# A change to a kernel

A Trainium2 kernel in Tile for eight cores. Each change is traced through the code before it is run; then its result is given, and at the end why.

## The reference

~~~python
import numpy as np
import jax
import jax.numpy as jnp
def _softmax(x, axis=-1):
    return jax.nn.softmax(x, axis=axis)
def _gelu(x):
    return jax.nn.gelu(x, approximate=True)
def _silu(x):
    return jax.nn.silu(x)
def _sigmoid(x):
    return jax.nn.sigmoid(x)
def _layernorm(x, axis=-1, eps=1e-05):
    m = jnp.mean(x, axis=axis, keepdims=True)
    v = jnp.var(x, axis=axis, keepdims=True)
    return (x - m) / jnp.sqrt(v + eps)
def _scatter_add(tgt, idx, src, axis=0):
    return tgt.at[idx].add(src)
def _segment_sum(src, seg, n):
    return jax.ops.segment_sum(src, seg, n)
kernel_name = 'mk_recurrent_d1_jaxref_r4_cca3bb'
def setup_float32(seed: int=0):
    np.random.seed(seed)
    _w = jnp.asarray
    def _L0_attn_setup():
        import jax, jax.numpy as jnp
        import numpy as np
        BATCH, SEQ, D_MODEL, N_HEADS, D_HEAD = (2, 512, 512, 16, 128)
        ATTN_SCALE = np.sqrt(D_HEAD).astype(np.float32)
        IGNORE = jnp.float32(-100000.0)
        key = jax.random.key(0)
        ks = jax.random.split(key, 5)
        init = 1.0 / np.sqrt(D_MODEL)
        return {'x': jax.random.normal(ks[0], (BATCH, SEQ, D_MODEL), jnp.float32), 'W_Q': jax.random.normal(ks[1], (N_HEADS, D_MODEL, D_HEAD), jnp.float32) * init, 'W_K': jax.random.normal(ks[2], (N_HEADS, D_MODEL, D_HEAD), jnp.float32) * init, 'W_V': jax.random.normal(ks[3], (N_HEADS, D_MODEL, D_HEAD), jnp.float32) * init, 'W_O': jax.random.normal(ks[4], (N_HEADS, D_HEAD, D_MODEL), jnp.float32) * init, 'b_Q': jnp.zeros((N_HEADS, D_HEAD), jnp.float32), 'b_K': jnp.zeros((N_HEADS, D_HEAD), jnp.float32), 'b_V': jnp.zeros((N_HEADS, D_HEAD), jnp.float32), 'b_O': jnp.zeros((D_MODEL,), jnp.float32)}
    _L0_attn_in = _L0_attn_setup()
    def _L0_ffn_setup():
        import jax, jax.numpy as jnp
        import numpy as np
        HIDDEN = 512
        INTER = 1408
        B, S = (2, 512)
        def _ternary(key, shape):
            return jax.random.randint(key, shape, -1, 2).astype(jnp.float32)
        key = jax.random.key(0)
        ks = jax.random.split(key, 7)
        x = jax.random.normal(ks[0], (B, S, HIDDEN), dtype=jnp.float32)
        gate_w = _ternary(ks[1], (INTER, HIDDEN))
        up_w = _ternary(ks[2], (INTER, HIDDEN))
        down_w = _ternary(ks[3], (HIDDEN, INTER))
        gate_s = jax.random.uniform(ks[4], (INTER,), minval=0.01, maxval=0.1, dtype=jnp.float32)
        up_s = jax.random.uniform(ks[5], (INTER,), minval=0.01, maxval=0.1, dtype=jnp.float32)
        down_s = jax.random.uniform(ks[6], (HIDDEN,), minval=0.01, maxval=0.1, dtype=jnp.float32)
        return {'x': x, 'gate_w': gate_w, 'up_w': up_w, 'down_w': down_w, 'gate_s': gate_s, 'up_s': up_s, 'down_s': down_s}
    _L0_ffn_in = _L0_ffn_setup()
    _d = {'L0_attn_x': _L0_attn_in['x'], 'L0_attn_W_Q': _L0_attn_in['W_Q'], 'L0_attn_W_K': _L0_attn_in['W_K'], 'L0_attn_W_V': _L0_attn_in['W_V'], 'L0_attn_W_O': _L0_attn_in['W_O'], 'L0_attn_b_Q': _L0_attn_in['b_Q'], 'L0_attn_b_K': _L0_attn_in['b_K'], 'L0_attn_b_V': _L0_attn_in['b_V'], 'L0_attn_b_O': _L0_attn_in['b_O'], 'L0_ffn_gate_w': _L0_ffn_in['gate_w'], 'L0_ffn_up_w': _L0_ffn_in['up_w'], 'L0_ffn_down_w': _L0_ffn_in['down_w'], 'L0_ffn_gate_s': _L0_ffn_in['gate_s'], 'L0_ffn_up_s': _L0_ffn_in['up_s'], 'L0_ffn_down_s': _L0_ffn_in['down_s']}
    _x0 = _d['L0_attn_x']
    _d['L0_attn_x'] = jax.random.normal(jax.random.fold_in(jax.random.key(0), 1), (4, 512, 512), dtype=_x0.dtype)
    del _x0
    return _d
def reference_float32(L0_attn_x, L0_attn_W_Q, L0_attn_W_K, L0_attn_W_V, L0_attn_W_O, L0_attn_b_Q, L0_attn_b_K, L0_attn_b_V, L0_attn_b_O, L0_ffn_gate_w, L0_ffn_up_w, L0_ffn_down_w, L0_ffn_gate_s, L0_ffn_up_s, L0_ffn_down_s):
    def _L0_attn_ref(x, W_Q, W_K, W_V, W_O, b_Q, b_K, b_V, b_O):
        import jax, jax.numpy as jnp
        import numpy as np
        BATCH, SEQ, D_MODEL, N_HEADS, D_HEAD = (2, 512, 512, 16, 128)
        ATTN_SCALE = np.sqrt(D_HEAD).astype(np.float32)
        IGNORE = jnp.float32(-100000.0)
        q = jnp.einsum('bpd,hde->bphe', x, W_Q) + b_Q
        k = jnp.einsum('bpd,hde->bphe', x, W_K) + b_K
        v = jnp.einsum('bpd,hde->bphe', x, W_V) + b_V
        scores = jnp.einsum('bqhe,bkhe->bhqk', q, k) / ATTN_SCALE
        S = x.shape[1]
        causal = jnp.tril(jnp.ones((S, S), bool))
        scores = jnp.where(causal, scores, IGNORE)
        attn = jax.nn.softmax(scores, axis=-1)
        z = jnp.einsum('bkhe,bhqk->bqhe', v, attn)
        out = jnp.einsum('bqhe,hed->bqd', z, W_O) + b_O
        return out
    def _L0_ffn_ref(x, gate_w, up_w, down_w, gate_s, up_s, down_s):
        import jax, jax.numpy as jnp
        import numpy as np
        HIDDEN = 512
        INTER = 1408
        B, S = (2, 512)
        def _ternary(key, shape):
            return jax.random.randint(key, shape, -1, 2).astype(jnp.float32)
        b, s, h = x.shape
        xf = x.reshape(b * s, h)
        g = jnp.einsum('th,ih->ti', xf, gate_w) * gate_s
        u = jnp.einsum('th,ih->ti', xf, up_w) * up_s
        hdn = jax.nn.silu(g) * u
        out = jnp.einsum('ti,hi->th', hdn, down_w) * down_s
        return out.reshape(b, s, -1)
    x = L0_attn_x
    xn = _layernorm(x, axis=-1)
    s = _L0_attn_ref(xn, L0_attn_W_Q, L0_attn_W_K, L0_attn_W_V, L0_attn_W_O, L0_attn_b_Q, L0_attn_b_K, L0_attn_b_V, L0_attn_b_O)
    g = _silu(_L0_ffn_ref(xn, L0_ffn_gate_w, L0_ffn_up_w, L0_ffn_down_w, L0_ffn_gate_s, L0_ffn_up_s, L0_ffn_down_s))
    x = x + s * g
    return x
_drawn_inputs = setup_float32
def setup_float32(seed=0):
    import zlib
    import numpy as np
    out = dict(_drawn_inputs(seed))
    spreads = {'L0_attn_b_Q': (0.0, 0.315),
     'L0_attn_b_K': (0.0, 0.8),
     'L0_attn_b_V': (0.0, 0.1),
     'L0_attn_b_O': (0.0, 0.1)}
    factors = {}
    for name, (base, spread) in spreads.items():
        noise = np.random.default_rng([zlib.crc32(name.encode()), seed]).standard_normal(out[name].shape)
        drawn = base * np.exp(spread * noise) if base else spread * noise
        out[name] = jnp.asarray(drawn.astype(out[name].dtype))
    for name, factor in factors.items():
        out[name] = (out[name] * factor).astype(out[name].dtype)
    return out
def setup_inputs():
    return {k: jnp.asarray(v).astype(jnp.bfloat16) for k, v in setup_float32(0).items()}
def reference(**inputs):
    out = reference_float32(**{k: v.astype(jnp.float32) for k, v in inputs.items()})
    return jax.tree.map(lambda v: v.astype(jnp.bfloat16), out)
~~~

## The kernel

This version passes the check below.

~~~python
import math
import concourse.bass as bass
import concourse.libnrt as libnrt
from concourse import mybir
from concourse.masks import make_identity
from concourse.replica_groups import get_dma_mask_from_physical
AF = mybir.ActivationFunctionType
ALU = mybir.AluOpType
AX = mybir.AxisListType
ET = mybir.EngineType
BF = mybir.dt.bfloat16
F32 = mybir.dt.float32
ALL = ("core_a", "core_b", "hbm")
NH = 8
NI = 176
NC_I = 11
SC = 1.0 / math.sqrt(128.0)
LO, HI = 1e-25, 1e20
def input_shard_spec():
    return {
        "L0_attn_x": (("core_a", "core_b"), None, None),
        "L0_attn_W_Q": ("hbm", None, None),
        "L0_attn_W_K": ("hbm", None, None),
        "L0_attn_W_V": ("hbm", None, None),
        "L0_attn_W_O": ("hbm", None, None),
        "L0_attn_b_Q": ("hbm", None),
        "L0_attn_b_K": ("hbm", None),
        "L0_attn_b_V": ("hbm", None),
        "L0_ffn_gate_w": (ALL, None),
        "L0_ffn_up_w": (ALL, None),
        "L0_ffn_down_w": (ALL, None),
        "L0_ffn_gate_s": (ALL,),
        "L0_ffn_up_s": (ALL,),
        "L0_ffn_down_s": (ALL,),
    }
def _target(arm, r):
    node = arm.pa.node_id
    lg = arm.logical - arm.logical % 8 + r
    pa = libnrt.PhysicalAddress.from_phys(libnrt.logical_to_physical_core_id(lg, node), node)
    return pa, get_dma_mask_from_physical(arm.pa.phys, pa.phys)
def _nbits(m):
    return bin(m).count("1")
def kernel(tc, ins, outs):
    nc = tc.nc
    I = {k[3:]: v for k, v in ins.items()}
    out = outs[0]
    x = I["attn_x"]
    with tc.sbuf_pool(name="const", bufs=1) as cp, tc.sbuf_pool(name="work", bufs=3) as wp, \
            tc.psum_pool(name="ps", bufs=2) as pp:
        x_sb = cp.tile([128, 4, 512], BF, name="x_sb")
        xm = cp.tile([128, 2, 512], BF, name="xm")
        vec = cp.tile([16, 128], BF, name="vec")
        gw = cp.tile([88, 2, 512], BF, name="gw")
        uw = cp.tile([88, 2, 512], BF, name="uw")
        raw = cp.tile([128, 2, 4, 176], BF, name="raw")
        gub = cp.tile([128, 2, 176], BF, name="gub")
        dw = cp.tile([64, 1408], BF, name="dw")
        fsc = cp.tile([64, 1], BF, name="fsc")
        fsf = cp.tile([64, 1], F32, name="fsf")
        WQ = cp.tile([128, NH, 512], BF, name="WQ")
        WK = cp.tile([128, NH, 512], BF, name="WK")
        WV = cp.tile([128, NH, 512], BF, name="WV")
        WO = cp.tile([128, NH, 512], BF, name="WO")
        bO = cp.tile([128, 512], BF, name="bO")
        mine = cp.tile([128, 2112], BF, name="mine")
        every = cp.tile([128, 8, 2112], BF, name="every")
        xn = cp.tile([128, 4, 512], BF, name="xn")
        xnT = cp.tile([128, 4, 512], BF, name="xnT")
        xnTm = cp.tile([128, 4, 256], BF, name="xnTm")
        bVb = cp.tile([128, NH, 128], BF, name="bVb")
        acc = cp.tile([128, 4, 512], F32, name="acc")
        sp = cp.tile([128, 4, 512], BF, name="sp")
        srecv = cp.tile([128, 2, 512], BF, name="srecv")
        stot = cp.tile([128, 2, 512], BF, name="stot")
        yg = cp.tile([128, 2, 512], BF, name="yg")
        gr = cp.tile([128, 8, 2, 512], BF, name="gr")
        for t, eng in ((0, nc.sync), (1, nc.scalar), (3, nc.sync), (2, nc.sync)):
            eng.dma_start(out=x_sb[:, t, :], in_=x[0, 128 * t:128 * t + 128, :])
        for w, wname in ((gw, "ffn_gate_w"), (uw, "ffn_up_w")):
            nc.sync.dma_start(out=w[:], in_=I[wname].rearrange("(a p) d -> p a d", a=2))
        def wload(dst, name, lo, hi):
            nc.sync.dma_start(out=dst[:, lo:hi, :],
                              in_=I[name][lo:hi].rearrange("h (p c) e -> p h (c e)", p=128))
        for lo, hi in ((0, 1), (1, 2), (2, 4), (4, 6), (6, 7), (7, 8)):
            wload(WQ, "attn_W_Q", lo, hi)
            wload(WK, "attn_W_K", lo, hi)
            wload(WV, "attn_W_V", lo, hi)
            if lo == 0:
                for k, bname in enumerate(("attn_b_Q", "attn_b_K")):
                    nc.sync.dma_start(out=vec[8 * k:8 * k + 8, :], in_=I[bname][:, :])
                nc.sync.dma_start(out=bVb[:], in_=I["attn_b_V"].rearrange("(o h) e -> o h e", o=1).broadcast_to([128, NH, 128]))
                for k, sname in enumerate(("ffn_gate_s", "ffn_up_s")):
                    nc.sync.dma_start(out=gub[:, k, :],
                                      in_=I[sname].rearrange("(o i) -> o i", o=1).broadcast_to([128, 176]))
            if lo == 1:
                nc.sync.dma_start(out=dw[:], in_=I["ffn_down_w"][:, :])
            if lo in (0, 1, 2, 6):
                lo, hi = (4, 8) if lo == 6 else (lo, hi)
                nc.sync.dma_start(out=WO[:, lo:hi, :], in_=I["attn_W_O"][lo:hi].rearrange("h e d -> e h d"))
        nc.sync.dma_start(out=bO[:], in_=I["attn_b_O"].rearrange("(o d) -> o d", o=1).broadcast_to([128, 512]))
        warm = cp.tile([128, 128], BF, name="warm")
        nc.vector.memset(warm[:], 0.0)
        tiny = cp.tile([128, 1], F32, name="tiny")
        nc.vector.memset(tiny[:], 1.0)
        mhalf = cp.tile([128, 1], F32, name="mhalf")
        nc.vector.memset(mhalf[:], -0.5)
        ident = cp.tile([128, 128], BF, name="ident")
        mv = cp.tile([128, 4, 2], F32, name="mv")
        rstd = cp.tile([128, 4], F32, name="rstd")
        ve = cp.tile([128, 1], F32, name="ve")
        nmean = cp.tile([128, 1], F32, name="nmean")
        bcol = cp.tile([128, 16], F32, name="bcol")
        stt = cp.tile([128, 3, 9], F32, name="stt")
        scr = cp.tile([128, 512], BF, name="scr")
        etiny = cp.tile([128, 2], F32, name="etiny")
        def warmup(n):
            pwm = pp.tile([128, 128], F32, name="z", bufs=1)
            for _ in range(n):
                nc.tensor.matmul(pwm[:], warm[:], warm[:], start=True, stop=True)
        def bn(t):
            nc.vector.bn_stats(stt[:, t, 0:6], x_sb[:, t, :])
        def aggr(t):
            nc.vector.bn_aggr(mv[:, t, :], stt[:, t, :])
        def rsq(t):
            var = mv[:, t, 1:2]
            if t == 3:
                nc.gpsimd.tensor_scalar(out=ve[:], in0=var, scalar1=1e-5, scalar2=None, op0=ALU.add)
                var = ve[:]
            nc.gpsimd.tensor_tensor(out=rstd[:, t:t + 1], in0=var, in1=mhalf[:], op=ALU.pow)
        def apply(t):
            nc.vector.tensor_scalar(out=xn[:, t, :], in0=x_sb[:, t, :], scalar1=mv[:, t, 0:1],
                                    scalar2=rstd[:, t:t + 1], op0=ALU.subtract, op1=ALU.mult)
        def act_mean(t):
            nc.scalar.activation(scr[:], x_sb[:, t, :], AF.Copy, scale=1.0 / 512, accum_out=mv[:, t, 0:1])
            nc.scalar.mul(nmean[:], mv[:, t, 0:1], -1.0 / math.sqrt(512.0))
        def act_var(t):
            nc.scalar.activation(scr[:], x_sb[:, t, :], AF.Square, bias=nmean[:], scale=1.0 / math.sqrt(512.0),
                                 accum_out=mv[:, t, 1:2])
        pxs = {}
        def xtr(t):
            px = pxs[t] = (pp.tile([128, 4, 128], BF, name="pt") if t in (0, 3) else
                           pp.tile([128, 4, 128], BF, name="z", bufs=1))
            xv = xn[:, t, :].rearrange("p (d c) -> p d c", c=4)
            for c in range(4):
                nc.tensor.transpose(px[:, c, :], xv[:, :, c], ident[:])
        def xev(t, eng):
            if t == 0:
                for c in (0, 2):
                    nc.scalar.copy(out=xnT[:, c:c + 2, 0:128], in_=pxs[t][:, c:c + 2, :])
                return
            (nc.vector.tensor_copy if eng == "v" else nc.scalar.copy)(out=xnT[:, :, 128 * t:128 * t + 128], in_=pxs[t][:])
        p0 = {}
        def proj0(t):
            lo, hi = 128 * t, 128 * t + 128
            for nm, W, cs in ((("q", WQ, (0, 1)), ("k", WK, (0, 1)), ("q", WQ, (2, 3)), ("k", WK, (2, 3)), ("v", WV, range(4)))
                              if t == 0 else (("q", WQ, range(4)), ("k", WK, range(4)), ("v", WV, range(4)))):
                if nm not in p0:
                    p0[nm] = pp.tile([128, 512], F32, name="s", bufs=3)
                for c in cs:
                    w, xx = W[:, 0, 128 * c:128 * c + 128], xnT[:, c, lo:hi]
                    if nm == "v":
                        w, xx = xx, w
                    nc.tensor.matmul(p0[nm][:, lo:hi], w, xx, start=c == 0, stop=c == 3)
        pgu = [pp.tile([128, 4, 256], BF, name="pj") for _ in range(2)]
        def gu_tr(k, a):
            wv = (gw, uw)[k][:, a, :].rearrange("p (d c) -> p d c", c=4)
            for c in range(4):
                nc.tensor.transpose(pgu[k][:, c, 88 * a:88 * a + 88], wv[:, :, c], ident[0:88, 0:88])
        def gu_ev(k):
            nc.scalar.copy(out=raw[:, k, :, :], in_=pgu[k][:, :, 0:176])
        def gu_scale(k):
            nc.gpsimd.tensor_tensor(out=mine[:, 704 * k:704 * k + 704].rearrange("p (c i) -> p c i", c=4),
                                    in0=raw[:, k, :, :], in1=gub[:, k, :].unsqueeze(1).broadcast_to([128, 4, 176]),
                                    op=ALU.mult)
        with tc.manual_schedule(engines={ET.PE, ET.DVE, ET.Activation, ET.Pool}):
            nc.scalar.activation(etiny[:, 0:1], tiny[:], AF.Exp)
            nc.vector.memset(stt[:, :, 6:8], 0.0)
            nc.vector.memset(stt[:, :, 8:9], 512 * 1e-5)
            make_identity(nc, ident[:])
            cap = cp.tile([128, 128], BF, name="cap")
            nc.gpsimd.memset(cap[:], 3e38)
            nc.gpsimd.affine_select(out=cap[:], in_=cap[:], pattern=[[1, 128]], compare_op=ALU.is_ge, fill=0.0,
                                    base=0, channel_multiplier=-1)
            warmup(36)
            act_mean(3)
            bn(0)
            aggr(0)
            rsq(0)
            bn(1)
            aggr(1)
            rsq(1)
            apply(0)
            act_var(3)
            rsq(3)
            gu_tr(0, 0)
            xtr(0)
            xev(0, "a")
            gu_tr(0, 1)
            gu_tr(1, 0)
            gu_tr(1, 1)
            apply(1)
            bn(2)
            aggr(2)
            rsq(2)
            mask = cp.tile([128, 512], BF, name="mask")
            nc.gpsimd.memset(mask[:], 0.0)
            nc.gpsimd.affine_select(out=mask[:, 384:512], in_=mask[:, 384:512], pattern=[[-1, 128]],
                                    compare_op=ALU.is_ge, fill=1e30, base=0, channel_multiplier=1)
            pid_p = nc.gpsimd.partition_id()
            half_p = pid_p % 2
            nc.gpsimd.dma_start(out=fsc[:], in_=I["ffn_down_s"].rearrange("(p a) -> p a", a=1))
            nc.gpsimd.dma_start(out=xm[:], in_=x[0, bass.ds(half_p * 256, 256), :].rearrange("(t p) d -> p t d", p=128))
            xtr(1)
            proj0(0)
            xev(1, "a")
            apply(3)
            xtr(3)
            proj0(1)
            xev(3, "a")
            gu_ev(0)
            gu_ev(1)
            apply(2)
            xtr(2)
            pv = pp.tile([128, 16], BF, name="pt")
            nc.tensor.transpose(pv[:], vec[:], ident[0:16, 0:16])
            xev(2, "v")
            proj0(3)
            nc.vector.tensor_scalar(out=bcol[:, 0:8], in0=pv[:, 0:8], scalar1=SC, scalar2=None, op0=ALU.mult)
            nc.vector.tensor_copy(out=bcol[:, 8:16], in_=pv[:, 8:16])
            proj0(2)
        def ffn_scale():
            gu_scale(0)
            gu_scale(1)
            nc.gpsimd.tensor_copy(out=fsf[:], in_=fsc[:])
            dv = dw[:].rearrange("p (r i) -> p r i", r=8)
            for lo, hi, i0, i1 in ((0, 1024, 0, 128), (1024, 1408, 128, 176)):
                nc.gpsimd.tensor_scalar(out=ds_[:, lo:hi].rearrange("p (r i) -> p r i", r=8), in0=dv[:, :, i0:i1],
                                        scalar1=fsf[:], scalar2=None, op0=ALU.mult)
        def ffn_down():
            pw = pp.tile([128, NC_I, 64], BF, name="pt")
            for c in range(NC_I):
                nc.tensor.transpose(pw[:, c, :], ds_[:, 128 * c:128 * c + 128], ident[0:64, 0:64])
            nc.scalar.copy(out=mine[:, 1408:2112].rearrange("p (c h) -> p c h", c=NC_I), in_=pw[:])
        ds_ = cp.tile([64, 1408], BF, name="ds_")
        ffn_scale()
        with tc.collective(replica_groups=[list(range(8))], shared_outs=[every[:], srecv[:], gr[:]], sems=5) as cc:
            sW, sS, sA, sB, sC = cc.sems
            ev = every
            left = cp.tile([128, 2, 4, 384], BF, name="left")
            ones = cp.tile([128, 1], BF, name="ones")
            nc.gpsimd.memset(ones[:], 1.0)
            ri = cp.tile([128, 4 * NH], F32, name="ri")
            TOFF = (0, 512, 896, 1152)
            st_ = {h: {} for h in range(NH)}
            def proj_q(h):
                pq = pp.tile([128, 512], F32, name="pj")
                for c in range(4):
                    nc.tensor.matmul(pq[:], WQ[:, h, 128 * c:128 * c + 128], xnT[:, c, :], start=c == 0, stop=c == 3)
                return pq
            def evac_q(h, pq):
                QT = wp.tile([128, 512], BF, name="QT")
                nc.scalar.activation(QT[:], pq[:], AF.Identity, bias=bcol[:, h:h + 1], scale=SC)
                st_[h]["QT"] = QT
            def proj_k(h):
                pk = pp.tile([128, 512], F32, name="pj")
                for c in range(4):
                    nc.tensor.matmul(pk[:], WK[:, h, 128 * c:128 * c + 128], xnT[:, c, :], start=c == 0, stop=c == 3)
                evac_k(h, pk)
            def evac_k(h, pk):
                KT = wp.tile([128, 512], BF, name="KT")
                nc.scalar.activation(KT[:], pk[:], AF.Identity, bias=bcol[:, 8 + h:9 + h])
                st_[h]["KT"] = KT
            def proj_v(h):
                pvv = pp.tile([128, 4, 128], F32, name="pj")
                for t in range(4):
                    for c in range(4):
                        nc.tensor.matmul(pvv[:, t, :], xnT[:, c, 128 * t:128 * t + 128],
                                         WV[:, h, 128 * c:128 * c + 128], start=c == 0, stop=c == 3)
                evac_v(h, pvv[:])
            def evac_v(h, pvv):
                V = st_[h]["V"] = wp.tile([128, 4, 128], BF, name="V")
                nc.vector.tensor_tensor(out=V[:], in0=pvv, in1=bVb[:, h, :].unsqueeze(1).broadcast_to([128, 4, 128]), op=ALU.add)
            def scores(h, js):
                d = st_[h]
                if "PT" not in d:
                    d["PT"] = wp.tile([128, 1280], BF, name="PT", bufs=2)
                PT = d["PT"]
                o0, o1 = TOFF[js[0]], TOFF[js[-1]] + 512 - 128 * js[-1]
                ps = pp.tile([128, 512], F32, name="s", bufs=3)
                for j in js:
                    n = 512 - 128 * j
                    o = TOFF[j] - o0
                    nc.tensor.matmul(ps[:, o:o + n], d["KT"][:, 128 * j:128 * j + 128], d["QT"][:, 128 * j:512],
                                     start=True, stop=True)
                nc.scalar.activation(PT[:, o0:o1], ps[:, 0:o1 - o0], AF.Exp)
                for j in js:
                    nc.vector.tensor_tensor(out=PT[:, TOFF[j]:TOFF[j] + 128], in0=PT[:, TOFF[j]:TOFF[j] + 128],
                                            in1=cap[:], op=ALU.min)
            def sums(h, eng=nc.gpsimd):
                PT = st_[h]["PT"]
                sm = st_[h]["sm"] = wp.tile([128, 384], BF, name="sm", bufs=2)
                eng.tensor_tensor(out=sm[:], in0=PT[:, 128:512], in1=PT[:, 512:896], op=ALU.add)
                eng.tensor_tensor(out=sm[:, 128:384], in0=sm[:, 128:384], in1=PT[:, 896:1152], op=ALU.add)
                eng.tensor_tensor(out=sm[:, 256:384], in0=sm[:, 256:384], in1=PT[:, 1152:1280], op=ALU.add)
            def rowsum(h):
                pr = pp.tile([128, 4], F32, name="pt") if h < NH - 1 else pp.tile([128, 4], F32, name="s", bufs=3)
                for i in range(4):
                    src = st_[h]["sm"][:, 128 * i - 128:128 * i] if i else st_[h]["PT"][:, 0:128]
                    nc.tensor.matmul(pr[:, i:i + 1], src, ones[:], start=True, stop=True)
                nc.vector.reciprocal(ri[:, 4 * h:4 * h + 4], pr[:])
            def pvmm(h):
                d = st_[h]
                pz = pp.tile([128, 512], F32, name="z", bufs=1)
                for j in range(4):
                    n = 512 - 128 * j
                    nc.tensor.matmul(pz[:, 128 * j:512], d["V"][:, j, :], d["PT"][:, TOFF[j]:TOFF[j] + n],
                                     start=j == 0, stop=j == 3)
                d["zT"] = wp.tile([128, 512], BF, name="zT", bufs=2)
                nc.scalar.copy(out=d["zT"][:], in_=pz[:])
            def w_o(h, ts, r=None, tag="pt", aside=False):
                for t in ts:
                    pw = pp.tile([128, 512], F32, name=tag, bufs=None if tag == "pt" else 1)
                    nc.tensor.matmul(pw[:], st_[h]["zT"][:, 128 * t:128 * t + 128], WO[:, h, :], start=True, stop=True)
                    dst = (sp if h == NH - 1 else acc)[:, t, :]
                    sc = 1.0 if r is None else r[:, 4 * h + t:4 * h + t + 1]
                    if aside:
                        tmp = wp.tile([128, 512], F32, name="tmp", bufs=2)
                        nc.scalar.activation(tmp[:], pw[:], AF.Copy, scale=sc)
                        nc.gpsimd.tensor_tensor(out=dst, in0=tmp[:], in1=acc[:, t, :], op=ALU.add)
                    elif h == 0:
                        nc.vector.tensor_scalar(out=dst, in0=pw[:], scalar1=sc, scalar2=None, op0=ALU.mult)
                    else:
                        nc.vector.scalar_tensor_tensor(out=dst, in0=pw[:], scalar=sc, in1=acc[:, t, :], op0=ALU.mult, op1=ALU.add)
            def safe_attention():
                POFF = (0, 128, 384, 768)
                QT, KT, P, PT, V, zT = (cp.tile(sh, BF, name="safe_" + nm) for nm, sh in (
                    ("QT", [128, 512]), ("KT", [128, 512]), ("P", [128, 1280]), ("PT", [128, 1280]),
                    ("V", [128, 4, 128]), ("zT", [128, 512])))
                mn, rs, rc = (cp.tile([128, 4], F32, name="safe_" + nm) for nm in ("mn", "rs", "rc"))
                nc.vector.memset(acc[:], 0.0)
                with tc.For_i(0, NH, 1) as h:
                    wq, wk, wv, wo, bv = (w[:, bass.ds(h, 1), :].rearrange("p o e -> p (o e)") for w in (WQ, WK, WV, WO, bVb))
                    bq, bk = bcol[:, bass.ds(h, 1)], bcol[:, bass.ds(h + 8, 1)]
                    for dst, w, bias, sc in ((QT, wq, bq, SC), (KT, wk, bk, 1.0)):
                        pq = pp.tile([128, 512], F32, name="pj")
                        for c in range(4):
                            nc.tensor.matmul(pq[:], w[:, 128 * c:128 * c + 128], xnT[:, c, :], start=c == 0, stop=c == 3)
                        nc.scalar.activation(dst[:], pq[:], AF.Identity, bias=bias, scale=sc)
                    pvv = pp.tile([128, 4, 128], F32, name="pj")
                    for t in range(4):
                        for c in range(4):
                            nc.tensor.matmul(pvv[:, t, :], xnT[:, c, 128 * t:128 * t + 128], wv[:, 128 * c:128 * c + 128],
                                             start=c == 0, stop=c == 3)
                    nc.vector.tensor_tensor(out=V[:], in0=pvv[:], in1=bv.unsqueeze(1).broadcast_to([128, 4, 128]), op=ALU.add)
                    for i in range(4):
                        n = 128 * (i + 1)
                        ps = pp.tile([128, 512], F32, name="s", bufs=3)
                        nc.tensor.matmul(ps[:, :n], QT[:, 128 * i:128 * i + 128], KT[:, :n], start=True, stop=True)
                        nc.vector.scalar_tensor_tensor(out=ps[:, :n], in0=ps[:, :n], scalar=-1.0, in1=mask[:, 512 - n:512],
                                                       op0=ALU.mult, op1=ALU.add)
                        nc.vector.tensor_reduce(out=mn[:, i:i + 1], in_=ps[:, :n], op=ALU.min, axis=AX.X)
                        nc.scalar.activation(P[:, POFF[i]:POFF[i] + n], ps[:, :n], AF.Exp, bias=mn[:, i:i + 1], scale=-1.0,
                                             accum_out=rs[:, i:i + 1])
                    nc.vector.reciprocal(rc[:], rs[:])
                    for i in range(4):
                        n = 128 * (i + 1)
                        nc.vector.tensor_scalar(out=P[:, POFF[i]:POFF[i] + n], in0=P[:, POFF[i]:POFF[i] + n],
                                                scalar1=rc[:, i:i + 1], scalar2=None, op0=ALU.mult)
                    for js in ((0, 1), (2, 3)):
                        o0, o1 = TOFF[js[0]], TOFF[js[-1]] + 512 - 128 * js[-1]
                        pa = pp.tile([128, 1024], BF, name="pt")
                        for j in js:
                            for i in range(j, 4):
                                o = TOFF[j] - o0 + 128 * (i - j)
                                nc.tensor.transpose(pa[:, o:o + 128], P[:, POFF[i] + 128 * j:POFF[i] + 128 * j + 128], ident[:])
                        nc.vector.tensor_copy(out=PT[:, o0:o1], in_=pa[:, 0:o1 - o0])
                    pz = pp.tile([128, 512], F32, name="s", bufs=3)
                    for j in range(4):
                        nc.tensor.matmul(pz[:, 128 * j:512], V[:, j, :], PT[:, TOFF[j]:TOFF[j] + 512 - 128 * j],
                                         start=j == 0, stop=j == 3)
                    nc.scalar.copy(out=zT[:], in_=pz[:])
                    for t in range(4):
                        pw = pp.tile([128, 512], F32, name="pt")
                        nc.tensor.matmul(pw[:], zT[:, 128 * t:128 * t + 128], wo, start=True, stop=True)
                        nc.vector.tensor_tensor(out=acc[:, t, :], in0=pw[:], in1=acc[:, t, :], op=ALU.add)
                nc.vector.tensor_copy(out=sp[:], in_=acc[:])
                nc.scalar.activation(etiny[:, 1:2], tiny[:], AF.Silu)
            ok = cp.tile([128, 2, 4 * NH], F32, name="ok")
            okb = cp.tile([128, 1], BF, name="okb")
            flag = cp.tile([1, 1], mybir.dt.int32, name="flag")
            def check_a():
                nc.vector.tensor_scalar(out=ok[:, 0, :], in0=ri[:], scalar1=LO, scalar2=None, op0=ALU.is_ge)
                nc.vector.scalar_tensor_tensor(out=ok[:, 1, :], in0=ri[:], scalar=HI, in1=ok[:, 0, :], op0=ALU.is_le, op1=ALU.mult)
                nc.vector.tensor_reduce(out=okb[:], in_=ok[:, 1, :], op=ALU.min, axis=AX.X)
            def check_b():
                pf = pp.tile([1, 1], F32, name="pt")
                nc.tensor.matmul(pf[:], okb[:], ones[:], start=True, stop=True)
                nc.vector.tensor_scalar(out=flag[:], in0=pf[:], scalar1=127.5, scalar2=None, op0=ALU.is_lt)
                return flag
            with tc.manual_schedule(engines={ET.PE, ET.DVE, ET.Activation}):
                evac_q(0, p0["q"])
                evac_k(0, p0["k"])
                evac_v(0, p0["v"][:].rearrange("p (t e) -> p t e", t=4))
                evac_q(1, proj_q(1))
                scores(0, (0,))
                scores(0, (1,))
                proj_k(1)
                scores(0, (2, 3))
                proj_v(1)
            sums(0, nc.vector)
            for h in range(1, NH - 1):
                scores(h, (0,))
                scores(h, (1,))
                if h > 1:
                    w_o(h - 2, (2,), ri)
                evac_q(h + 1, proj_q(h + 1))
                scores(h, (2, 3))
                sums(h)
                if h > 1:
                    w_o(h - 2, (3,), ri)
                pvmm(h - 1)
                proj_k(h + 1)
                rowsum(h - 1)
                if h == 2:
                    ffn_down()
                    nW = cc.remote_dma_broadcast_einops(every[:], mine[:], remote_sem=sW, repeat="R p f -> S p R f")
                w_o(h - 1, (0,), ri)
                proj_v(h + 1)
                w_o(h - 1, (1,), ri)
                if h == 5:
                    cc.wait_inc(sW, nW, acquire=[every[:]])
                    nc.gpsimd.tensor_copy(out=xnTm[:], in_=xnT[:, :, bass.ds(half_p * 256, 256)])
                    for k in range(2):
                        for q in range(4):
                            o = 704 * k + 176 * q + 128
                            nc.gpsimd.tensor_copy(out=left[:, k, q, :].rearrange("p (r j) -> p r j", r=8), in_=ev[:, :, o:o + 48])
            hds = [cp.tile([128, NC_I, 128], BF, name=f"hd{t}") for t in range(2)]
            def gu_mm(tt, g, k):
                tk = slice(128 * tt, 128 * tt + 128)
                cs = range(4 * g, min(4 * g + 4, NC_I))
                pd = pp.tile([128, 512], F32, name="s", bufs=3) if k == 0 else \
                    pp.tile([128, 512], F32, name="pj" if tt == 0 else "pt")
                for n, c in enumerate(cs):
                    for q in range(4):
                        wt = (ev[:, c, 704 * k + 176 * q:704 * k + 176 * q + 128] if c < 8
                              else left[:, k, q, 128 * (c - 8):128 * (c - 7)])
                        nc.tensor.matmul(pd[:, 128 * n:128 * n + 128], wt, xnTm[:, q, tk], start=q == 0, stop=q == 3)
                return pd
            def gu_act(tt, g, pg):
                w = 128 * min(4, NC_I - 4 * g)
                sg = wp.tile([128, 512], BF, name="sg")
                nc.scalar.activation(sg[:, :w], pg[:, :w], AF.Silu)
                return sg
            def gu_mul(tt, g, pu, sg):
                n = min(4, NC_I - 4 * g)
                nc.vector.tensor_tensor(out=hds[tt][:, 4 * g:4 * g + n, :].rearrange("p c t -> p (c t)"), in0=pu[:, :128 * n],
                                        in1=sg[:, :128 * n], op=ALU.mult)
            def gate_up(tt, g):
                pg, pu = gu_mm(tt, g, 0), gu_mm(tt, g, 1)
                gu_mul(tt, g, pu, gu_act(tt, g, pg))
            PIECES = (((0, 512),), ((0, 256), (256, 512)))
            SEMS = ((sA,), (sB, sC))
            def dn_mm(tt, c0, c1, pdn, cs=range(NC_I)):
                for c in cs:
                    nc.tensor.matmul(pdn[:, :c1 - c0], hds[tt][:, c, :],
                                     ev[:, c0 // 64:c1 // 64, 1408 + 64 * c:1408 + 64 * c + 64],
                                     start=c == 0, stop=c == NC_I - 1)
            def dn_ev(tt, c0, c1, pdn):
                w = c1 - c0
                gg = wp.tile([128, 512], BF, name="gg")
                nc.scalar.activation(gg[:, :w], pdn[:, :w], AF.Silu)
                nc.vector.tensor_tensor(out=yg[:, tt, c0:c1], in0=gg[:, :w], in1=stot[:, tt, c0:c1], op=ALU.mult)
                nc.vector.tensor_tensor(out=gr[:, 0, tt, c0:c1], in0=yg[:, tt, c0:c1], in1=xm[:, tt, c0:c1], op=ALU.add)
            def send(tt):
                ov = out.rearrange("b (s t p) d -> t p (b s) d", s=2, t=2)[tt]
                for arm in tc.SwitchCoreId([ET.Pool, ET.SP], n=128):
                    me = arm.logical % 8
                    if not me and tt:
                        for c0, c1 in PIECES[tt]:
                            nc.sync.dma_start(out=ov[:, 0, c0:c1], in_=gr[:, 0, tt, c0:c1])
                    for (c0, c1), sem in zip(PIECES[tt], SEMS[tt]):
                        if me:
                            pa, m = _target(arm, 0)
                            cc.remote_dma_fused([bass.RemoteDMATransfer(
                                dma_engine_mask=m, srcs=[yg[:, tt, c0:c1], xm[:, tt, c0:c1]],
                                dsts=[bass.Dst(gr[:, me, tt, c0:c1], rid=pa.rid, pnc=pa.pnc, write_sem=sem.sem)], alu_op=1)])
                        else:
                            yo = gr[:, tt:, tt, c0:c1]
                            tot = 0
                            for r in range(1, 8):
                                pa, _ = _target(arm, r)
                                tot += _nbits(get_dma_mask_from_physical(pa.phys, arm.pa.phys))
                            cc.wait_inc(sem, tot, acquire=[yo])
                            nc.sync.dma_start(out=ov[:, tt:, c0:c1], in_=yo)
            L = NH - 1
            with tc.manual_schedule(engines={ET.PE, ET.DVE, ET.Activation}):
                scores(L, (0,))
                scores(L, (1,))
                w_o(L - 2, (2,), ri)
                pg0 = gu_mm(0, 0, 0)
                scores(L, (2, 3))
                sums(L)
                w_o(L - 2, (3,), ri)
                pvmm(L - 1)
                rowsum(L - 1)
                nc.scalar.activation(etiny[:, 1:2], ri[:, 4 * L - 1:4 * L], AF.Silu)
                pu0 = gu_mm(0, 0, 1)
                w_o(L - 1, (0,), ri)
                sg0 = gu_act(0, 0, pg0)
                pvmm(L)
                w_o(L - 1, (1,), ri)
                rowsum(L)
                check_a()
                pg1 = gu_mm(0, 1, 0)
                w_o(L - 1, (2,), ri)
                w_o(L - 1, (3,), ri, "z", True)
                sg1 = gu_act(0, 1, pg1)
                flag = check_b()
                gu_mul(0, 0, pu0, sg0)
                pu1 = gu_mm(0, 1, 1)
                w_o(L, (2,), ri)
                w_o(L, (0,), ri, "z", True)
                pg2 = gu_mm(0, 2, 0)
                sg2 = gu_act(0, 2, pg2)
                w_o(L, (3,), ri)
                w_o(L, (1,), ri, "pt", True)
                gu_mul(0, 1, pu1, sg1)
                pu2 = gu_mm(0, 2, 1)
                gu_mul(0, 2, pu2, sg2)
                bad = nc.values_load(flag[:], min_val=0, max_val=1,
                                     skip_runtime_bounds_check_because="flag is the result of a comparison")
                pd0 = pp.tile([128, 512], F32, name="z", bufs=1)
                with tc.If(bad == 1, preferred_fallthrough_block=False) as branch:
                    safe_attention()
                    dn_mm(0, 0, 512, pd0)
                with branch.Else():
                    dn_mm(0, 0, 512, pd0)
            spb = cp.tile([128, 2, 512], BF, name="spb")
            for arm in tc.SwitchCoreId([ET.Pool], n=128):
                me = arm.logical % 8
                pa, m = _target(arm, me ^ 1)
                oh = 1 - (me & 1)
                cc.remote_dma(srecv[:], sp[:, 2 * oh:2 * oh + 2, :], remote_sem=sS, pid=pa.pnc, routing_id=pa.rid,
                              dma_engine_mask=m)
                cc.wait_inc(sS, _nbits(m), acquire=[srecv[:]])
            for t in range(2):
                own = sp[:, bass.ds(half_p * 2 + t, 1), :].rearrange("p t d -> p (t d)")
                nc.gpsimd.tensor_tensor(out=spb[:, t, :], in0=own, in1=bO[:], op=ALU.add)
            nc.vector.tensor_tensor(out=stot[:], in0=spb[:], in1=srecv[:], op=ALU.add)
            dn_ev(0, 0, 512, pd0)
            send(0)
            with tc.manual_schedule(engines={ET.PE, ET.DVE, ET.Activation}):
                for g in range(3):
                    gate_up(1, g)
                pds = [pp.tile([128, 512], F32, name="pj") if k % 2 else pp.tile([128, 512], F32, name="s", bufs=3) for k in range(4)]
                for k, cs in ((0, range(8)), (1, range(6)), (0, range(8, NC_I)), (1, range(6, NC_I))):
                    dn_mm(1, 128 * k, 128 * k + 128, pds[k], cs)
                    if cs[-1] == NC_I - 1:
                        dn_ev(1, 128 * k, 128 * k + 128, pds[k])
                for k in range(2, 4):
                    dn_mm(1, 128 * k, 128 * k + 128, pds[k])
                    dn_ev(1, 128 * k, 128 * k + 128, pds[k])
            send(1)
~~~

## The check

Each version is built for the chip and then run in the instruction-level simulator with its race detector on. The run must end, and the outputs must be finite and agree with the reference within bounds. A version can fail by a data race, a semaphore race, a deadlock, NaN or inf, wrong values, a read of memory that it has not written, or a refusal by the build. The simulator fills memory that was never written with NaN and refuses most reads of bytes that still belong to an earlier tile. Tile gives a tile its slot at its first write; tiles of one tag take their slots in the order in which the code first writes them, while other ready work may be reordered; a deadlock over slots is found when the kernel is built.

## Change 1, to the kernel above

~~~diff
--- before.py
+++ after.py
@@ -49,7 +49,8 @@
             tc.psum_pool(name="ps", bufs=2) as pp:
         x_sb = cp.tile([128, 4, 512], BF, name="x_sb")
         xm = cp.tile([128, 2, 512], BF, name="xm")
-        vec = cp.tile([16, 128], BF, name="vec")
+        zpad = cp.tile([128, 1536], BF, name="zpad")
+        vec, ds_ = zpad[:, 0:128], zpad[:, 128:1536]
         gw = cp.tile([88, 2, 512], BF, name="gw")
         uw = cp.tile([88, 2, 512], BF, name="uw")
         raw = cp.tile([128, 2, 4, 176], BF, name="raw")
@@ -100,8 +101,7 @@
         nc.sync.dma_start(out=bO[:], in_=I["attn_b_O"].rearrange("(o d) -> o d", o=1).broadcast_to([128, 512]))
         warm = cp.tile([128, 128], BF, name="warm")
         nc.vector.memset(warm[:], 0.0)
-        tiny = cp.tile([128, 1], F32, name="tiny")
-        nc.vector.memset(tiny[:], 1.0)
+        nc.vector.memset(zpad[:], 0.0)
         mhalf = cp.tile([128, 1], F32, name="mhalf")
         nc.vector.memset(mhalf[:], -0.5)
         ident = cp.tile([128, 128], BF, name="ident")
@@ -173,7 +173,7 @@
                                     in0=raw[:, k, :, :], in1=gub[:, k, :].unsqueeze(1).broadcast_to([128, 4, 176]),
                                     op=ALU.mult)
         with tc.manual_schedule(engines={ET.PE, ET.DVE, ET.Activation, ET.Pool}):
-            nc.scalar.activation(etiny[:, 0:1], tiny[:], AF.Exp)
+            nc.scalar.activation(etiny[:, 0:1], mhalf[:], AF.Exp)
             nc.vector.memset(stt[:, :, 6:8], 0.0)
             nc.vector.memset(stt[:, :, 8:9], 512 * 1e-5)
             make_identity(nc, ident[:])
@@ -222,7 +222,7 @@
             apply(2)
             xtr(2)
             pv = pp.tile([128, 16], BF, name="pt")
-            nc.tensor.transpose(pv[:], vec[:], ident[0:16, 0:16])
+            nc.tensor.transpose(pv[:], vec, ident[:, 0:16])
             xev(2, "v")
             proj0(3)
             nc.vector.tensor_scalar(out=bcol[:, 0:8], in0=pv[:, 0:8], scalar1=SC, scalar2=None, op0=ALU.mult)
@@ -234,20 +234,19 @@
             nc.gpsimd.tensor_copy(out=fsf[:], in_=fsc[:])
             dv = dw[:].rearrange("p (r i) -> p r i", r=8)
             for lo, hi, i0, i1 in ((0, 1024, 0, 128), (1024, 1408, 128, 176)):
-                nc.gpsimd.tensor_scalar(out=ds_[:, lo:hi].rearrange("p (r i) -> p r i", r=8), in0=dv[:, :, i0:i1],
+                nc.gpsimd.tensor_scalar(out=ds_[0:64, lo:hi].rearrange("p (r i) -> p r i", r=8), in0=dv[:, :, i0:i1],
                                         scalar1=fsf[:], scalar2=None, op0=ALU.mult)
         def ffn_down():
             pw = pp.tile([128, NC_I, 64], BF, name="pt")
             for c in range(NC_I):
-                nc.tensor.transpose(pw[:, c, :], ds_[:, 128 * c:128 * c + 128], ident[0:64, 0:64])
+                nc.tensor.transpose(pw[:, c, :], ds_[:, 128 * c:128 * c + 128], ident[:, 0:64])
             nc.scalar.copy(out=mine[:, 1408:2112].rearrange("p (c h) -> p c h", c=NC_I), in_=pw[:])
-        ds_ = cp.tile([64, 1408], BF, name="ds_")
         ffn_scale()
         with tc.collective(replica_groups=[list(range(8))], shared_outs=[every[:], srecv[:], gr[:]], sems=5) as cc:
             sW, sS, sA, sB, sC = cc.sems
             ev = every
             left = cp.tile([128, 2, 4, 384], BF, name="left")
-            ones = cp.tile([128, 1], BF, name="ones")
+            ones = cp.tile([128, 128], BF, name="ones")
             nc.gpsimd.memset(ones[:], 1.0)
             ri = cp.tile([128, 4 * NH], F32, name="ri")
             TOFF = (0, 512, 896, 1152)
@@ -306,7 +305,7 @@
                 pr = pp.tile([128, 4], F32, name="pt") if h < NH - 1 else pp.tile([128, 4], F32, name="s", bufs=3)
                 for i in range(4):
                     src = st_[h]["sm"][:, 128 * i - 128:128 * i] if i else st_[h]["PT"][:, 0:128]
-                    nc.tensor.matmul(pr[:, i:i + 1], src, ones[:], start=True, stop=True)
+                    nc.tensor.matmul(pr[:, i:i + 1], src, ones[:, 0:1], start=True, stop=True)
                 nc.vector.reciprocal(ri[:, 4 * h:4 * h + 4], pr[:])
             def pvmm(h):
                 d = st_[h]
@@ -384,7 +383,7 @@
                         nc.tensor.matmul(pw[:], zT[:, 128 * t:128 * t + 128], wo, start=True, stop=True)
                         nc.vector.tensor_tensor(out=acc[:, t, :], in0=pw[:], in1=acc[:, t, :], op=ALU.add)
                 nc.vector.tensor_copy(out=sp[:], in_=acc[:])
-                nc.scalar.activation(etiny[:, 1:2], tiny[:], AF.Silu)
+                nc.scalar.activation(etiny[:, 1:2], mhalf[:], AF.Silu)
             ok = cp.tile([128, 2, 4 * NH], F32, name="ok")
             okb = cp.tile([128, 1], BF, name="okb")
             flag = cp.tile([1, 1], mybir.dt.int32, name="flag")
@@ -393,9 +392,9 @@
                 nc.vector.scalar_tensor_tensor(out=ok[:, 1, :], in0=ri[:], scalar=HI, in1=ok[:, 0, :], op0=ALU.is_le, op1=ALU.mult)
                 nc.vector.tensor_reduce(out=okb[:], in_=ok[:, 1, :], op=ALU.min, axis=AX.X)
             def check_b():
-                pf = pp.tile([1, 1], F32, name="pt")
-                nc.tensor.matmul(pf[:], okb[:], ones[:], start=True, stop=True)
-                nc.vector.tensor_scalar(out=flag[:], in0=pf[:], scalar1=127.5, scalar2=None, op0=ALU.is_lt)
+                pf = pp.tile([128, 1], F32, name="pt")
+                nc.tensor.matmul(pf[:], ones[:], okb[:], start=True, stop=True)
+                nc.vector.tensor_scalar(out=flag[:], in0=pf[0:1, :], scalar1=127.5, scalar2=None, op0=ALU.is_lt)
                 return flag
             with tc.manual_schedule(engines={ET.PE, ET.DVE, ET.Activation}):
                 evac_q(0, p0["q"])
@@ -515,9 +514,9 @@
                 w_o(L - 1, (2,), ri)
                 w_o(L - 1, (3,), ri, "z", True)
                 sg1 = gu_act(0, 1, pg1)
-                flag = check_b()
                 gu_mul(0, 0, pu0, sg0)
                 pu1 = gu_mm(0, 1, 1)
+                flag = check_b()
                 w_o(L, (2,), ri)
                 w_o(L, (0,), ri, "z", True)
                 pg2 = gu_mm(0, 2, 0)
~~~

### Trace

1. Hunks, in order.
 - `vec` and `ds_` become column views of a new tile `zpad` [128, 1536] BF: columns 0:128 and 128:1536.
 - `tiny` and its memset go; `nc.vector.memset(zpad[:], 0.0)` takes their place.
 - The Exp preload reads `mhalf`.
 - The bias transpose takes all 128 rows of `vec` with `ident[:, 0:16]`; output `pv` [128, 16], tag `pt`.
 - `ffn_scale` writes `ds_[0:64, ...]`.
 - `ffn_down` transposes 128 rows with `ident[:, 0:64]`; the old `ds_` tile goes.
 - `ones` grows to [128, 128]; `rowsum` takes `ones[:, 0:1]`.
 - The Silu preload in `safe_attention` reads `mhalf`.
 - `check_b` makes `pf` [128, 1] from `ones` and `okb`, and reads `pf[0:1, :]`.
 - The call of `check_b` moves after `gu_mul(0, 0, ...)` and `pu1`.

2. Who writes `zpad[:, 0:128]`, and in what order? In the load loop, on the first trip with `lo == 0`:
 `nc.sync.dma_start(out=vec[8 * k:8 * k + 8, :], in_=I[bname][:, :])`.
 For k = 0 this fills partitions 0-7 with b_Q; for k = 1, partitions 8-15 with b_K. `NH` is 8, so each is [8, 128] and the shapes agree. The later trips (lo = 1, 2, 4, 6, 7) do not write `vec`. After the loop come the bO load, `warm` and its memset, and then `nc.vector.memset(zpad[:], 0.0)`.

3. Does that memset cover the loaded biases? `zpad[:]` is 128 partitions by 1536 columns; `vec` is partitions 0-127, columns 0:128. The 16 loaded rows lie inside it. The memset is traced after the two DMAs, so it is a write after a write to the same bytes. Tile's dependencies run in code order: the Vector memset waits for the DMAs and then writes zeros. Moving ready work does not help, since this memset is not ready before the DMAs land. No later line writes `vec`.

4. Could this be a race instead? Both accesses are to one tile through views of it, so the access history sees the overlap and a semaphore wait orders them. A deadlock is not visible either: the sync DMAs have fresh tiles as destinations and wait on nothing from Vector. Work that depends on the memset only starts later.

5. Follow the zeros. `nc.tensor.transpose(pv[:], vec, ident[:, 0:16])` gives in.T @ identity: out[m, n] = vec[n, m] for n below 16, all 0. Then `bcol[:, 0:8]` is SC times 0 and `bcol[:, 8:16]` is 0. `evac_q` uses `bias=bcol[:, h:h + 1]` and `evac_k` uses `bias=bcol[:, 8 + h:9 + h]`, so every head's Q and K lose their biases. Head 0 (`p0["q"]`), a middle head and head 7 alike are affected. `safe_attention` reads the same `bcol`, so that branch has them zero too.

6. Does the reference care? `setup_float32` draws b_Q as 0.315 times noise and b_K as 0.8 times noise. For one query, the terms with b_K are the same for every key and leave the softmax unchanged, so losing b_K alone would vanish. The term b_Q·k differs from key to key. With 128 entries of spread 0.315 against k of about unit spread, divided by sqrt(128), it moves each score by about 0.3. Softmax weights then shift by roughly 30 percent, head by head. The product s * g shifts by a comparable share of its attention part, and x is added unchanged. Everything stays finite, since zero is a legal bias. The shift is far above bf16 rounding.

7. Are the wider transposes sound otherwise? `vec` rows 16-127 are zeros from the memset, so no unwritten byte enters the contraction. The output columns number 16, matching `ident[:, 0:16]`; output dtype BF equals input BF. For `ds_`, rows 64-127 are memset zeros and rows 0-63 are written by `ffn_scale` on GpSimd, after the memset in code order, so those values survive. Columns 128 + 0:1024 and 128 + 1024:1408 cover the 1408 read by the eleven transposes. Whether the builder demands a square identity of the input's rows is not in the printed lines; under the stated product in.T @ identity the shapes are consistent.

8. Is `mhalf` written before the preload? Its memset is above the `manual_schedule` block; Exp of -0.5 and Silu of -0.5 are finite, and `etiny` feeds nothing else.

9. `check_b`: ones is [128, 128], okb [128, 1], both BF; out is [128, 1], each row the sum of okb. `pf[0:1, :]` gives the old scalar, 128 when all pass, so `is_lt` 127.5 gives 0. The output column is 4 bytes of one bank. `check_a` writes `okb` earlier, and `rowsum` still takes one column of ones.

10. Does the moved call upset tag `pt`? Around it, `w_o(L - 1, (2,))` takes `pt`, `w_o(L - 1, (3,))` takes `z`, `pu1` is `pj` because `tt == 0`, then `pf` takes `pt`, then `w_o(L, (2,))`. The order of first writes within `pt` is as before, and `flag` still precedes `values_load`.

11. Space: `zpad` at 3072 bytes equals `vec` plus `ds_` (256 + 2816), and `ones` adds about 254 bytes. The large const and work tiles sum to roughly 193,000 bytes against about 212,992 usable, so there is ample room.

12. Weighing: the memset of `zpad` after the bias loads is certain on every schedule that respects the tracked write order, and it removes b_Q from every score. The outputs stay finite, so the expected failure is disagreement with the reference. A refusal of the rectangular identity is possible but unsupported by the printed lines; a small chance remains that the bounds tolerate the lost b_Q.

Verdict before the run: it gives wrong values (chance of passing: 5 in 100).

### Result

The version gave wrong values.

~~~text
AssertionError: relative error 8.037708e-02 > 2e-2
assert 0.08037708052761444 < 0.02
~~~

## Trying a fix

Steps 3 and 5 found this fault: the zeroed biases explain the relative error 8.037708e-02 against the bound 2e-2. The repair must keep rows 16-127 zero and let the loads land last, so `nc.vector.memset(zpad[:], 0.0)` belongs directly after the views, before every load.

~~~diff
--- before.py
+++ after.py
@@ -52,4 +52,5 @@
         zpad = cp.tile([128, 1536], BF, name="zpad")
         vec, ds_ = zpad[:, 0:128], zpad[:, 128:1536]
+        nc.vector.memset(zpad[:], 0.0)
         gw = cp.tile([88, 2, 512], BF, name="gw")
         uw = cp.tile([88, 2, 512], BF, name="uw")
@@ -102,5 +103,4 @@
         warm = cp.tile([128, 128], BF, name="warm")
         nc.vector.memset(warm[:], 0.0)
-        nc.vector.memset(zpad[:], 0.0)
         mhalf = cp.tile([128, 1], F32, name="mhalf")
         nc.vector.memset(mhalf[:], -0.5)
~~~

The two bias loads now follow the memset in code order and wait for it, so rows 0-15 of `vec` keep b_Q and b_K while the padding stays zero. The new wait of the load queue on Vector closes no cycle, since the memset waits for nothing, and no space is added. The failed run already got through the build and the wider transposes; only a second value error hidden under the first could remain, which is unlikely. Chance of passing: 95 in 100.

The patched version passed the check.

The run confirms that with the zeros written first the outputs agree with the reference. It does not show any one hunk sound alone, and the patched version was not run on a chip. The patch cures the fault and keeps all of the change but the memset's place. It gives up some freedom: the bias loads now wait for the memset, and so does whatever stands behind them on the sync queue.

## Why change 1 failed

The rule that decides the case is that overlapping writes to one tile, made through any of its views, take effect in the order in which the code writes them. It comes from Tile's tracking of accesses. Before the change `vec` was a tile of [16, 128] that the two loads filled whole, and no memset touched it. A chip would be harmed too, since the program itself orders the zeros last.

The trace in hindsight. Steps 2, 3 and 5 decided it, and they hold. Step 6 rightly separates b_Q from b_K; its "roughly 30 percent" was an estimate of the shift in the softmax weights, while the message gives only the error of the whole output.

Step 7 left open whether the builder takes the rectangular identity. The failing version built and ran, and the patched version keeps that form and passes, so the doubt is settled for this build. The space total of step 11 was a rough sum; the build shows only that the tiles fit.

To carry over. When a small tile is folded into a padded tile that is zeroed whole, check that the memset stands in the code before every write, by a load or by an engine, whose bytes it covers and whose data is still to be read, since Tile keeps overlapping writes in code order, through whichever view they are made.
